# A change to a kernel

A Trainium2 kernel in raw Bass. Each change is traced through the code before it is run; then its result is given, and at the end why.

## The reference

~~~python
import numpy as np
import jax
import jax.numpy as jnp
def _softmax(x, axis=-1):
    return jax.nn.softmax(x, axis=axis)
def _gelu(x):
    return jax.nn.gelu(x, approximate=True)
def _silu(x):
    return jax.nn.silu(x)
def _sigmoid(x):
    return jax.nn.sigmoid(x)
def _layernorm(x, axis=-1, eps=1e-05):
    m = jnp.mean(x, axis=axis, keepdims=True)
    v = jnp.var(x, axis=axis, keepdims=True)
    return (x - m) / jnp.sqrt(v + eps)
def _scatter_add(tgt, idx, src, axis=0):
    return tgt.at[idx].add(src)
def _segment_sum(src, seg, n):
    return jax.ops.segment_sum(src, seg, n)
kernel_name = 'mk_cond_resid_d1_seqx_r2_4806c4'
def setup_inputs(seed: int=0):
    np.random.seed(seed)
    _w = jnp.asarray
    def _rec_inputs():
        import jax
        import jax.numpy as jnp
        _rk = jax.random.key(seed)
        x = 0.000341 + 1 * jax.random.normal(jax.random.fold_in(_rk, 1), (4, 1024, 512), jnp.float32)
        _lenS = 1024 - jax.random.randint(jax.random.fold_in(_rk, 7), (4,), 0, max(1, 1024 // 4) + 1, jnp.int32)
        _lenS2 = 1024 - jax.random.randint(jax.random.fold_in(_rk, 8), (4,), 0, max(1, 1024 // 4) + 1, jnp.int32)
        cond_512 = -0.003599 + 1.01223 * jax.random.normal(jax.random.fold_in(_rk, 11), (4, 256), jnp.float32)
        return (x, cond_512)
    x, cond_512 = _rec_inputs()
    def _L0_cond_setup():
        import jax, jax.numpy as jnp
        import numpy as np
        B, L, D = (8, 1024, 512)
        key = jax.random.key(seed)
        k0, k1, k2, k3 = jax.random.split(key, 4)
        hidden0 = jax.random.normal(k0, (B, D // 2), dtype=jnp.float32)
        hidden1 = jax.random.normal(k1, (B, D // 2), dtype=jnp.float32)
        x = jax.random.normal(k2, (B, L, D), dtype=jnp.float32)
        W = jax.random.normal(k3, (3 * D, D), dtype=jnp.float32) * (1.0 / np.sqrt(3 * D))
        b = jnp.zeros((D,), dtype=jnp.float32)
        return {'hidden0': hidden0, 'hidden1': hidden1, 'x': x, 'W': W, 'b': b}
    _L0_cond_all = _L0_cond_setup()
    _L0_cond_in = {k: v for k, v in _L0_cond_all.items() if k in ('W', 'b')}
    del _L0_cond_all
    return {'x': x, 'cond_512': cond_512, 'L0_cond_W': _L0_cond_in['W'], 'L0_cond_b': _L0_cond_in['b']}
def reference(x, cond_512, L0_cond_W, L0_cond_b):
    import jax
    import jax.numpy as jnp
    def _L0_cond_ref(hidden0, hidden1, x, W, b):
        import jax, jax.numpy as jnp
        import numpy as np
        B, L, D = (8, 1024, 512)
        hidden = jnp.concatenate([hidden0, hidden1], axis=-1)
        x_mean = jnp.mean(x, axis=1, keepdims=True)
        ones_L = jnp.ones((1, L, 1), dtype=x.dtype)
        fused = jnp.concatenate([x, x_mean * ones_L, hidden[:, None, :] * ones_L], axis=-1)
        relation = jax.nn.relu(jnp.einsum('bld,do->blo', fused, W) + b)
        return relation
    x = x + _L0_cond_ref(cond_512, cond_512, x, L0_cond_W, L0_cond_b)
    return x
_drawn_inputs = setup_inputs
def setup_inputs(seed=0):
    import zlib
    import numpy as np
    out = dict(_drawn_inputs(seed))
    spreads = {'L0_cond_b': (0.0, 0.1)}
    factors = {}
    for name, (base, spread) in spreads.items():
        noise = np.random.default_rng([zlib.crc32(name.encode()), seed]).standard_normal(out[name].shape)
        drawn = base * np.exp(spread * noise) if base else spread * noise
        out[name] = jnp.asarray(drawn.astype(out[name].dtype))
    for name, factor in factors.items():
        out[name] = (out[name] * factor).astype(out[name].dtype)
    return out
~~~

## The kernel

This version passes the check below.

~~~python
from contextlib import ExitStack
import concourse.bass as bass
from concourse import mybir
F32 = mybir.dt.float32
F32R = mybir.dt.float32r
BF16 = mybir.dt.bfloat16
ALU = mybir.AluOpType
ACT = mybir.ActivationFunctionType
P = 128
Q = 32
NQ = P // Q
NL = 512
HL = NL // 2
LB = NL // Q
XT_BANKS = 2
Y_BANKS = 4
SLOTS = 4
RING = 4
WARM = 14
def build(nc, x, cond, w, bvec, out):
    B, L, D = x.shape
    C = cond.shape[1]
    NK = D // P
    H = L // NL
    G = B * H
    CK = C // P
    LAST = G - 1
    assert D == NK * P and D == NQ * NK * Q and H == 2 and w.shape == (3 * D, D) and 2 * C == D
    assert NK % XT_BANKS == 0 and NK == Y_BANKS == RING
    pieces = [(0, l, HL, k) for l in (0, HL) for k in range(NK)]
    pieces += [(g, 0, NL, k) for g in range(1, G) for k in range(NK)]
    def pieces_to(g):
        return NK * g + NK * (g > 0 if isinstance(g, int) else 1)
    tiles = [(g, 0, NL, t) for g in range(LAST) for t in range(NK)]
    tiles += [(LAST, l, HL, t) for l in (0, HL) for t in range(NK)]
    def steps_of_x(n):
        g, _l, _nl, t = tiles[n]
        if g == 0:
            return 2 if t < NK // 2 else 0
        return 1 if g + SLOTS - 1 < G else 0
    xv = x.rearrange("b (h lb lm) (j e) -> (b h) j lm lb e", h=H, lm=Q, j=NQ)
    ov = out.rearrange("b (h lb lm) (j e) -> (b h) j lm lb e", h=H, lm=Q, j=NQ)
    wv = w[0:2 * D, :].rearrange("(s j k m) o -> s j m k o", s=2, j=NQ, m=Q)
    w3v = w[2 * D:3 * D, :].rearrange("(r p k) o -> r p k o", r=2, k=CK)
    cv = cond.rearrange("b (p k) -> p b k", k=CK)
    def by_tile(rows):
        return rows.rearrange("p (j t m) -> p t j m", j=NQ, t=NK)
    def as_tiles(rows):
        return rows.rearrange("p t (j m) -> p t j m", j=NQ)
    with ExitStack() as ctx:
        def sb(name, shape, dt=F32):
            return ctx.enter_context(nc.sbuf_tensor(name, shape, dt))
        def psum(name, shape):
            return ctx.enter_context(nc.psum_tensor(name, shape, F32))
        def sem(name):
            return ctx.enter_context(nc.semaphore(name))
        xa = sb("xa", [P, G, LB, P])
        w1 = sb("w1", [P, NK, D])
        w2 = sb("w2", [P, NK, D])
        w3 = sb("w3", [P, 2, CK, D])
        w3sum = sb("w3sum", [P, CK, D])
        w2x = sb("w2x", [P, NK, D])
        ones = sb("ones", [P, P])
        w1h = sb("w1h", [P, NK, NK, P], F32R)
        w1l = sb("w1l", [P, NK, NK, P], F32R)
        xh = sb("xh", [P, SLOTS, NK, NL], F32R)
        xl = sb("xl", [P, SLOTS, NK, NL], F32R)
        relu_t = sb("relu_t", [P, RING, NL])
        back = sb("back", [P, RING, LB, Q])
        cond_c = sb("cond_c", [P, B, CK])
        cond_t = sb("cond_t", [P, CK, NQ, Q])
        b_row = sb("b_row", [P, D])
        xsum = sb("xsum", [P, G + 1, NK])
        bsum = sb("bsum", [P, NK])
        const_row = sb("const_row", [P, P])
        bias_row = sb("bias_row", [P, P])
        bias = sb("bias", [P, B, NK, Q])
        warm = sb("warm", [P, NL], BF16)
        act_warm = sb("act_warm", [P, 1])
        ps_xt = psum("ps_xt", [P, XT_BANKS, NL])
        ps_y = psum("ps_y", [P, Y_BANKS, NL])
        ps_b = psum("ps_b", [P, D])
        x0_landed = [sem(f"x0_landed{h}") for h in range(2)]
        x_landed = [sem(f"x_landed{h}") for h in range(H)]
        w1_landed = [sem(f"w1_landed{k}") for k in range(2)]
        w1_q23_landed = [sem(f"w1_q23_landed{k}") for k in range(2)]
        w2_landed, w3_landed, small_landed = sem("w2_landed"), sem("w3_landed"), sem("small_landed")
        stored = sem("stored")
        warm_zeroed, cond_zeroed, ones_set = sem("warm_zeroed"), sem("cond_zeroed"), sem("ones_set")
        w1h_ready, w1l_ready, w3_added = sem("w1h_ready"), sem("w1l_ready"), sem("w3_added")
        cond_spread, const_summed, const_ready = sem("cond_spread"), sem("const_summed"), sem("const_ready")
        halves_summed, bsum_ready = sem("halves_summed"), sem("bsum_ready")
        w2x_ready, w2x_paired, w2x_summed = sem("w2x_ready"), sem("w2x_paired"), sem("w2x_summed")
        mean_done, bias_summed, bias_ready = sem("mean_done"), sem("bias_summed"), sem("bias_ready")
        xt_ready, xh_ready, xl_ready = sem("xt_ready"), sem("xh_ready"), sem("xl_ready")
        y_ready, y_saved, relu_done = sem("y_ready"), sem("y_saved"), sem("relu_done")
        turned_back, added = sem("turned_back"), sem("added")
        def load_x0(eng, half):
            lbs = slice(half * LB // 2, (half + 1) * LB // 2)
            for j in range(NQ):
                eng.dma_start(xa[Q * j:Q * j + Q, 0, lbs], xv[0, j, :, lbs]).then_inc(x0_landed[half], 16)
        def load_w1(eng, half, quadrants, landed):
            ks = slice(half * NK // 2, (half + 1) * NK // 2)
            for j in quadrants:
                eng.dma_start(w1[Q * j:Q * j + Q, ks], wv[0, j, :, ks]).then_inc(landed[half], 16)
        block = ctx.enter_context(nc.Block())
        @block.sync
        def _(sp):
            def load_x(g, h):
                for j in range(NQ):
                    sp.dma_start(xa[Q * j:Q * j + Q, g], xv[g, j]).then_inc(x_landed[h], 16)
            load_x0(sp, 0)
            load_w1(sp, 1, range(0, 2), w1_landed)
            load_x0(sp, 1)
            load_x(1, 1)
            sp.dma_start(cond_c[:], cv).then_inc(small_landed, 16)
            sp.dma_start(b_row[:], bvec.partition_broadcast(P)).then_inc(small_landed, 16)
            for j in range(NQ):
                sp.dma_start(w2[Q * j:Q * j + Q], wv[1, j]).then_inc(w2_landed, 16)
            for r in range(2):
                sp.dma_start(w3[:, r], w3v[r]).then_inc(w3_landed, 16)
            load_x(2, 0)
            with sp.Fori(1, B - 1) as b:
                sp.wait_ge(x_landed[1], 16 * NQ * b)
                load_x(H * b + 1, 1)
                sp.wait_ge(x_landed[0], 16 * NQ * b)
                load_x(H * b + 2, 0)
            sp.wait_ge(x_landed[1], 16 * NQ * (B - 1))
            load_x(LAST, 1)
            with sp.Fori(0, LAST) as g:
                sp.wait_ge(added, NK * g + NK)
                for j in range(NQ):
                    sp.dma_start(ov[g, j], xa[Q * j:Q * j + Q, g]).then_inc(stored, 16)
            for half in range(2):
                sp.wait_ge(added, NK * (LAST + half + 1))
                lbs = slice(half * LB // 2, (half + 1) * LB // 2)
                for j in range(NQ):
                    sp.dma_start(ov[LAST, j, :, lbs], xa[Q * j:Q * j + Q, LAST, lbs]).then_inc(stored, 16)
            sp.wait_ge(stored, 16 * NQ * (G + 1))
        @block.gpsimd
        def _(pool):
            load_w1(pool, 0, range(2, NQ), w1_q23_landed)
            load_w1(pool, 1, range(2, NQ), w1_q23_landed)
            nc.gpsimd.memset(cond_t[:], 0.0).then_inc(cond_zeroed, 1)
            for k in range(NK):
                pool.wait_ge(w1_landed[k // 2], 16 * NQ // 2)
                pool.wait_ge(w1_q23_landed[k // 2], 16 * NQ // 2)
                pool.wait_ge(w1h_ready, k + 1)
                nc.gpsimd.tensor_tensor(as_tiles(w1l[:, k]), by_tile(w1[:, k]), as_tiles(w1h[:, k]),
                                        ALU.subtract).then_inc(w1l_ready, 1)
            def mean_terms(b):
                for n in range(2):
                    pool.wait_ge(w2x_ready, NK * b + 2 * n + 2)
                    nc.gpsimd.tensor_tensor(w2x[:, 2 * n], w2x[:, 2 * n], w2x[:, 2 * n + 1], ALU.add
                                            ).then_inc(w2x_paired, 1)
                pool.wait_ge(w2x_paired, 2 * b + 2)
                nc.gpsimd.tensor_tensor(w2x[:, 0], w2x[:, 0], w2x[:, 2], ALU.add).then_inc(w2x_summed, 1)
            def residual(g, t, n, lbs=slice(0, LB)):
                pool.wait_ge(turned_back, n)
                rows = xa[:, g, lbs, Q * t:Q * t + Q]
                nc.gpsimd.tensor_tensor(rows, rows, back[:, t % RING, 0:lbs.stop - lbs.start], ALU.add).then_inc(added, 1)
            pool.wait_ge(small_landed, 16 * 2)
            pool.wait_ge(cond_zeroed, 1)
            for j in range(NQ):
                nc.gpsimd.tensor_copy(cond_t[:, :, j, 0:B], cond_c[:].rearrange("p b k -> p k b")).then_inc(cond_spread, 1)
            pool.wait_ge(w3_landed, 16 * 2)
            nc.gpsimd.tensor_tensor(w3sum[:], w3[:, 0], w3[:, 1], ALU.add).then_inc(w3_added, 1)
            mean_terms(0)
            for t in range(NK):
                residual(0, t, t + 1)
            mean_terms(1)
            with pool.Fori(1, B - 1) as b:
                for t in range(NK):
                    residual(H * b - 1, t, NK * (H * b - 1) + t + 1)
                for t in range(NK):
                    residual(H * b, t, NK * H * b + t + 1)
                mean_terms(b + 1)
            for n, (g, l, nl, t) in enumerate(tiles):
                if g >= G - H - 1:
                    residual(g, t, n + 1, slice(l // Q, (l + nl) // Q))
        @block.scalar
        def _(act):
            load_w1(act, 0, range(0, 2), w1_landed)
            act.wait_ge(ones_set, 1)
            nc.scalar.activation(act_warm[:], ones[:, 0:1], ACT.Relu)
            def w1_high(k):
                act.wait_ge(w1_landed[k // 2], 16 * NQ // 2)
                act.wait_ge(w1_q23_landed[k // 2], 16 * NQ // 2)
                nc.scalar.activation(as_tiles(w1h[:, k]), by_tile(w1[:, k]), ACT.Copy).then_inc(w1h_ready, 1)
            def x_high(n):
                g, l, nl, k = pieces[n]
                part = g + 1 if g else l // HL
                act.wait_ge(xt_ready, n + 1)
                nc.scalar.activation(xh[:, g % SLOTS, k, l:l + nl], ps_xt[:, n % XT_BANKS, 0:nl], ACT.Copy,
                                     accum_out=xsum[:, part, k:k + 1]).then_inc(xh_ready, 1)
            def mean_row(k):
                nc.scalar.activation(w2x[:, k], w2[:, k], ACT.Copy, scale=bsum[:, k:k + 1]).then_inc(w2x_ready, 1)
            def mean_rows(b):
                act.wait_ge(mean_done, b)
                act.wait_ge(bsum_ready, b + 1)
                for k in range(NK):
                    mean_row(k)
            def save(n):
                act.wait_ge(y_ready, n + 1)
                nc.scalar.activation(relu_t[:, n], ps_y[:, n], ACT.Copy).then_inc(y_saved, 1)
            def relu(n):
                g, l, nl, t = tiles[n]
                products = ps_y[:, t, l:l + nl]
                if g == 0:
                    act.wait_ge(y_saved, n + 1)
                    products = relu_t[:, t]
                else:
                    act.wait_ge(y_ready, n + 1)
                    act.wait_ge(turned_back, n + 1 - RING)
                nc.scalar.activation(relu_t[:, t, 0:nl], products, ACT.Relu,
                                     bias=bias[:, g // H, t, g // H:g // H + 1]).then_inc(relu_done, 1)
            mean_at = [NK + 1] + [NK * H * (b - 1) + NK - 1 for b in range(2, B)]
            for k in range(NK):
                x_high(k)
                w1_high(k)
            for n in range(NK, pieces_to(H)):
                x_high(n)
            act.wait_ge(bsum_ready, 1)
            act.wait_ge(w2_landed, 16 * NQ)
            n_x = pieces_to(H)
            for k in range(NK):
                x_high(n_x + k)
                save(k)
                mean_row(k)
            n_x += NK
            for n, (g, l, nl, t) in enumerate(tiles):
                if n % (H * NK) == 0 and l == 0:
                    act.wait_ge(bias_ready, g // H + 1)
                relu(n)
                for _n in range(steps_of_x(n)):
                    x_high(n_x)
                    n_x += 1
                if n in mean_at:
                    mean_rows(mean_at.index(n) + 1)
        @block.vector
        def _(dve):
            def turn_x(n):
                g, l, nl, k = pieces[n]
                if k == 0:
                    if g == 0:
                        dve.wait_ge(x0_landed[l // HL], 16 * NQ)
                    else:
                        dve.wait_ge(x_landed[g % H], 16 * NQ * ((g + 1) // H))
                if n >= XT_BANKS:
                    dve.wait_ge(xl_ready, n + 1 - XT_BANKS)
                nc.vector.transpose(ps_xt[:, n % XT_BANKS, 0:nl],
                                    xa[:, g, l // Q:(l + nl) // Q, Q * k:Q * k + Q]).then_inc(xt_ready, 1)
            def x_low(n):
                g, l, nl, k = pieces[n]
                dve.wait_ge(xh_ready, n + 1)
                nc.vector.tensor_tensor(xl[:, g % SLOTS, k, l:l + nl], ps_xt[:, n % XT_BANKS, 0:nl],
                                        xh[:, g % SLOTS, k, l:l + nl], ALU.subtract).then_inc(xl_ready, 1)
            def turn_back(n):
                g, l, nl, t = tiles[n]
                dve.wait_ge(relu_done, n + 1)
                if n >= RING:
                    dve.wait_ge(added, n + 1 - RING)
                nc.vector.transpose(back[:, t, 0:nl // Q], relu_t[:, t, 0:nl].rearrange("p (lb om) -> p lb om", om=Q)
                                    ).then_inc(turned_back, 1)
            def batch_sum(b):
                if b == 0:
                    nc.vector.tensor_tensor(xsum[:, 1], xsum[:, 0], xsum[:, 1], ALU.add).then_inc(halves_summed, 1)
                    dve.wait_ge(halves_summed, 1)
                else:
                    dve.wait_ge(w2x_ready, NK * b)
                nc.vector.tensor_tensor(bsum[:], xsum[:, H * b + 1], xsum[:, H * b + 2], ALU.add).then_inc(bsum_ready, 1)
            def sum_bias(b):
                dve.wait_ge(mean_done, b + 1)
                for j in range(NQ):
                    rows, cols = slice(Q * j, Q * j + Q), slice(P * j, P * j + P)
                    nc.vector.scalar_tensor_tensor(out=bias_row[rows], in0=ps_b[rows, cols], scalar=1.0 / L, in1=const_row[rows],
                                                   op0=ALU.mult, op1=ALU.add).then_inc(bias_summed, 1)
                dve.wait_ge(bias_summed, NQ * (b + 1))
                nc.vector.transpose(bias[:, b], bias_row[:].rearrange("p (t b) -> p t b", b=Q)).then_inc(bias_ready, 1)
            def turn_and_split(first, end):
                for n in range(first, end):
                    early = n + 1 < end and pieces[n + 1][3] > 0
                    if early:
                        turn_x(n + 1)
                    x_low(n)
                    if n + 1 < end and not early:
                        turn_x(n + 1)
            nc.vector.memset(warm[:], 0.0).then_inc(warm_zeroed, 1)
            nc.vector.memset(ones[:], 1.0).then_inc(ones_set, 1)
            turn_x(0)
            turn_and_split(0, pieces_to(H))
            batch_sum(0)
            turn_x(pieces_to(H))
            turn_and_split(pieces_to(H), pieces_to(H + 1))
            dve.wait_ge(const_summed, 1)
            dve.wait_ge(small_landed, 16 * 2)
            for j in range(NQ):
                rows, cols = slice(Q * j, Q * j + Q), slice(P * j, P * j + P)
                nc.vector.tensor_tensor(const_row[rows], ps_b[rows, cols], b_row[rows, cols], ALU.add).then_inc(const_ready, 1)
            n_x = pieces_to(H + 1)
            dve.wait_ge(const_ready, NQ)
            sum_bias(0)
            turn_x(n_x)
            for n, (g, l, nl, t) in enumerate(tiles):
                turn_back(n)
                if n % (H * NK) == H * NK - 1 and g // H + 1 < B:
                    sum_bias(g // H + 1)
                for _n in range(steps_of_x(n)):
                    if n_x + 1 < len(pieces):
                        turn_x(n_x + 1)
                    x_low(n_x)
                    n_x += 1
                    g_next = pieces[n_x - 1][0]
                    if n_x == pieces_to(g_next + 1) and g_next % H == H - 1:
                        batch_sum(g_next // H)
        @block.tensor
        def _(pe):
            pe.wait_ge(warm_zeroed, 1)
            for _n in range(WARM):
                nc.tensor.matmul(ps_b[:], warm[:, 0:P], warm[:], start=True, stop=True)
            def mm(t, ls, lhs, rhs, start=False, stop=False):
                return nc.tensor.matmul(ps_y[:, t, ls], lhs, rhs, start=start, stop=stop, skip_group_check=True)
            def product(slot, k, t, ls=slice(0, NL)):
                mm(t, ls, w1h[:, k, t], xh[:, slot, k, ls], start=(k == 0))
                mm(t, ls, w1h[:, k, t], xl[:, slot, k, ls])
                return mm(t, ls, w1l[:, k, t], xh[:, slot, k, ls], stop=(k == NK - 1))
            def tile(g, slot, t):
                for k in range(NK):
                    if t == 0:
                        pe.wait_ge(xl_ready, pieces_to(g) + k + 1)
                    last = product(slot, k, t)
                last.then_inc(y_ready, 1)
            def mean_bias(b):
                pe.wait_ge(w2x_summed, b + 1)
                nc.tensor.matmul(ps_b[:], ones[:], w2x[:, 0], start=True, stop=True).then_inc(mean_done, 1)
            for half in range(2):
                ls = slice(half * HL, (half + 1) * HL)
                for k in range(NK):
                    pe.wait_ge(xl_ready, NK * half + k + 1)
                    if half == 0:
                        pe.wait_ge(w1h_ready, k + 1)
                    for t in range(NK):
                        mm(t, ls, w1h[:, k, t], xh[:, 0, k, ls], start=(half == 0 and k == 0))
                        mm(t, ls, w1h[:, k, t], xl[:, 0, k, ls])
            for t in range(NK):
                for k in range(NK):
                    if t == 0:
                        pe.wait_ge(w1l_ready, k + 1)
                    last = mm(t, slice(0, NL), w1l[:, k, t], xh[:, 0, k], stop=(k == NK - 1))
                last.then_inc(y_ready, 1)
            pe.wait_ge(cond_spread, NQ)
            pe.wait_ge(w3_added, 1)
            for k in range(CK):
                last = nc.tensor.matmul(ps_b[:], cond_t[:, k].rearrange("p j b -> p (j b)"), w3sum[:, k],
                                        start=(k == 0), stop=(k == CK - 1))
            last.then_inc(const_summed, 1)
            for t in range(NK):
                pe.wait_ge(y_saved, t + 1)
                tile(1, 1, t)
                if t == 1:
                    pe.wait_ge(const_ready, NQ)
                    mean_bias(0)
            def even_group(b):
                for t in range(NK):
                    pe.wait_ge(relu_done, NK * (H * b - 1) + t + 1)
                    tile(H * b, (H * b) % SLOTS, t)
                    if t == 2:
                        pe.wait_ge(bias_ready, b)
                        mean_bias(b)
            with pe.Fori(1, B - 1) as b:
                even_group(b)
                for t in range(NK):
                    pe.wait_ge(relu_done, NK * H * b + t + 1)
                    tile(H * b + 1, (H * b + 1) % SLOTS, t)
            even_group(B - 1)
            for n, (g, l, nl, t) in enumerate(tiles):
                if g == LAST:
                    pe.wait_ge(relu_done, n + 1 - Y_BANKS)
                    for k in range(NK):
                        if n == NK * LAST:
                            pe.wait_ge(xl_ready, pieces_to(g) + k + 1)
                        last = product(g % SLOTS, k, t, slice(l, l + nl))
                    last.then_inc(y_ready, 1)
_INS = ['x', 'cond_512', 'L0_cond_W', 'L0_cond_b']
_OUTS = [((4, 1024, 512), 'float32')]
def kernel(**inputs):
    import numpy as _np
    import concourse.bacc as _bacc
    from concourse import mybir as _mybir
    from concourse.bass_utils import run_bass_kernel_spmd as _run
    nc = _bacc.Bacc("TRN2", target_bir_lowering=False, num_devices=1)
    arrays, args = {}, []
    for name in _INS:
        a = _np.ascontiguousarray(inputs[name])
        arrays[f"in_{name}_dram"] = a
        args.append(nc.dram_tensor(f"in_{name}_dram", a.shape, _mybir.dt.from_np(a.dtype), kind="ExternalInput").ap())
    for i, (shape, dtype) in enumerate(_OUTS):
        dt = _mybir.dt.from_np(_np.dtype(dtype))
        args.append(nc.dram_tensor(f"out_{i}_dram", shape, dt, kind="ExternalOutput").ap())
    build(nc, *args)
    r = _run(nc, [arrays], core_ids=[0])
    return r.results[0]["out_0_dram"]
~~~

## The check

Each version is built for the chip and then run in the instruction-level simulator with its race detector on. The run must end, and the outputs must be finite and agree with the reference within bounds. A version can fail by a data race, a semaphore race, a deadlock, NaN or inf, wrong values, a read of memory that it has not written, or a refusal by the build. The simulator fills memory that was never written with NaN and refuses most reads of bytes that still belong to an earlier tile.

## Change 1, to the kernel above

~~~diff
--- before.py
+++ after.py
@@ -15,7 +15,8 @@
 XT_BANKS = 2
 Y_BANKS = 4
 SLOTS = 4
-RING = 4
+RELU_RING = 8
+BACK_RING = 4
 WARM = 14
 def build(nc, x, cond, w, bvec, out):
     B, L, D = x.shape
@@ -26,18 +27,18 @@
     CK = C // P
     LAST = G - 1
     assert D == NK * P and D == NQ * NK * Q and H == 2 and w.shape == (3 * D, D) and 2 * C == D
-    assert NK % XT_BANKS == 0 and NK == Y_BANKS == RING
+    assert NK % XT_BANKS == 0 and NK == Y_BANKS == BACK_RING and RELU_RING == H * NK
     pieces = [(0, l, HL, k) for l in (0, HL) for k in range(NK)]
     pieces += [(g, 0, NL, k) for g in range(1, G) for k in range(NK)]
     def pieces_to(g):
         return NK * g + NK * (g > 0 if isinstance(g, int) else 1)
     tiles = [(g, 0, NL, t) for g in range(LAST) for t in range(NK)]
     tiles += [(LAST, l, HL, t) for l in (0, HL) for t in range(NK)]
-    def steps_of_x(n):
+    def steps_of_x(n, ahead):
+        return 1 if SLOTS <= tiles[n][0] + ahead < G else 0
+    def relu_slot(n):
         g, _l, _nl, t = tiles[n]
-        if g == 0:
-            return 2 if t < NK // 2 else 0
-        return 1 if g + SLOTS - 1 < G else 0
+        return g % H * NK + t
     xv = x.rearrange("b (h lb lm) (j e) -> (b h) j lm lb e", h=H, lm=Q, j=NQ)
     ov = out.rearrange("b (h lb lm) (j e) -> (b h) j lm lb e", h=H, lm=Q, j=NQ)
     wv = w[0:2 * D, :].rearrange("(s j k m) o -> s j m k o", s=2, j=NQ, m=Q)
@@ -59,14 +60,14 @@
         w2 = sb("w2", [P, NK, D])
         w3 = sb("w3", [P, 2, CK, D])
         w3sum = sb("w3sum", [P, CK, D])
-        w2x = sb("w2x", [P, NK, D])
+        w2x = sb("w2x", [P, D])
         ones = sb("ones", [P, P])
         w1h = sb("w1h", [P, NK, NK, P], F32R)
         w1l = sb("w1l", [P, NK, NK, P], F32R)
         xh = sb("xh", [P, SLOTS, NK, NL], F32R)
         xl = sb("xl", [P, SLOTS, NK, NL], F32R)
-        relu_t = sb("relu_t", [P, RING, NL])
-        back = sb("back", [P, RING, LB, Q])
+        relu_t = sb("relu_t", [P, RELU_RING, NL])
+        back = sb("back", [P, BACK_RING, LB, Q])
         cond_c = sb("cond_c", [P, B, CK])
         cond_t = sb("cond_t", [P, CK, NQ, Q])
         b_row = sb("b_row", [P, D])
@@ -79,7 +80,8 @@
         act_warm = sb("act_warm", [P, 1])
         ps_xt = psum("ps_xt", [P, XT_BANKS, NL])
         ps_y = psum("ps_y", [P, Y_BANKS, NL])
-        ps_b = psum("ps_b", [P, D])
+        ps_const = psum("ps_const", [P, D])
+        ps_mean = psum("ps_mean", [P, D])
         x0_landed = [sem(f"x0_landed{h}") for h in range(2)]
         x_landed = [sem(f"x_landed{h}") for h in range(H)]
         w1_landed = [sem(f"w1_landed{k}") for k in range(2)]
@@ -90,7 +92,7 @@
         w1h_ready, w1l_ready, w3_added = sem("w1h_ready"), sem("w1l_ready"), sem("w3_added")
         cond_spread, const_summed, const_ready = sem("cond_spread"), sem("const_summed"), sem("const_ready")
         halves_summed, bsum_ready = sem("halves_summed"), sem("bsum_ready")
-        w2x_ready, w2x_paired, w2x_summed = sem("w2x_ready"), sem("w2x_paired"), sem("w2x_summed")
+        w2x_step = sem("w2x_step")
         mean_done, bias_summed, bias_ready = sem("mean_done"), sem("bias_summed"), sem("bias_ready")
         xt_ready, xh_ready, xl_ready = sem("xt_ready"), sem("xh_ready"), sem("xl_ready")
         y_ready, y_saved, relu_done = sem("y_ready"), sem("y_saved"), sem("relu_done")
@@ -148,35 +150,21 @@
                 pool.wait_ge(w1h_ready, k + 1)
                 nc.gpsimd.tensor_tensor(as_tiles(w1l[:, k]), by_tile(w1[:, k]), as_tiles(w1h[:, k]),
                                         ALU.subtract).then_inc(w1l_ready, 1)
-            def mean_terms(b):
-                for n in range(2):
-                    pool.wait_ge(w2x_ready, NK * b + 2 * n + 2)
-                    nc.gpsimd.tensor_tensor(w2x[:, 2 * n], w2x[:, 2 * n], w2x[:, 2 * n + 1], ALU.add
-                                            ).then_inc(w2x_paired, 1)
-                pool.wait_ge(w2x_paired, 2 * b + 2)
-                nc.gpsimd.tensor_tensor(w2x[:, 0], w2x[:, 0], w2x[:, 2], ALU.add).then_inc(w2x_summed, 1)
             def residual(g, t, n, lbs=slice(0, LB)):
                 pool.wait_ge(turned_back, n)
                 rows = xa[:, g, lbs, Q * t:Q * t + Q]
-                nc.gpsimd.tensor_tensor(rows, rows, back[:, t % RING, 0:lbs.stop - lbs.start], ALU.add).then_inc(added, 1)
+                nc.gpsimd.tensor_tensor(rows, rows, back[:, t, 0:lbs.stop - lbs.start], ALU.add).then_inc(added, 1)
             pool.wait_ge(small_landed, 16 * 2)
             pool.wait_ge(cond_zeroed, 1)
             for j in range(NQ):
                 nc.gpsimd.tensor_copy(cond_t[:, :, j, 0:B], cond_c[:].rearrange("p b k -> p k b")).then_inc(cond_spread, 1)
             pool.wait_ge(w3_landed, 16 * 2)
             nc.gpsimd.tensor_tensor(w3sum[:], w3[:, 0], w3[:, 1], ALU.add).then_inc(w3_added, 1)
-            mean_terms(0)
-            for t in range(NK):
-                residual(0, t, t + 1)
-            mean_terms(1)
-            with pool.Fori(1, B - 1) as b:
+            with pool.Fori(0, LAST) as g:
                 for t in range(NK):
-                    residual(H * b - 1, t, NK * (H * b - 1) + t + 1)
-                for t in range(NK):
-                    residual(H * b, t, NK * H * b + t + 1)
-                mean_terms(b + 1)
+                    residual(g, t, NK * g + t + 1)
             for n, (g, l, nl, t) in enumerate(tiles):
-                if g >= G - H - 1:
+                if g == LAST:
                     residual(g, t, n + 1, slice(l // Q, (l + nl) // Q))
         @block.scalar
         def _(act):
@@ -193,50 +181,43 @@
                 act.wait_ge(xt_ready, n + 1)
                 nc.scalar.activation(xh[:, g % SLOTS, k, l:l + nl], ps_xt[:, n % XT_BANKS, 0:nl], ACT.Copy,
                                      accum_out=xsum[:, part, k:k + 1]).then_inc(xh_ready, 1)
-            def mean_row(k):
-                nc.scalar.activation(w2x[:, k], w2[:, k], ACT.Copy, scale=bsum[:, k:k + 1]).then_inc(w2x_ready, 1)
-            def mean_rows(b):
-                act.wait_ge(mean_done, b)
-                act.wait_ge(bsum_ready, b + 1)
-                for k in range(NK):
-                    mean_row(k)
             def save(n):
                 act.wait_ge(y_ready, n + 1)
-                nc.scalar.activation(relu_t[:, n], ps_y[:, n], ACT.Copy).then_inc(y_saved, 1)
+                nc.scalar.activation(relu_t[:, relu_slot(n)], ps_y[:, n], ACT.Copy).then_inc(y_saved, 1)
             def relu(n):
                 g, l, nl, t = tiles[n]
-                products = ps_y[:, t, l:l + nl]
+                products, slot = ps_y[:, t, l:l + nl], relu_slot(n)
                 if g == 0:
                     act.wait_ge(y_saved, n + 1)
-                    products = relu_t[:, t]
+                    products = relu_t[:, slot]
                 else:
                     act.wait_ge(y_ready, n + 1)
-                    act.wait_ge(turned_back, n + 1 - RING)
-                nc.scalar.activation(relu_t[:, t, 0:nl], products, ACT.Relu,
+                    if n >= RELU_RING:
+                        act.wait_ge(turned_back, n + 1 - RELU_RING)
+                if n % (H * NK) == 0 and l == 0:
+                    act.wait_ge(bias_ready, g // H + 1)
+                nc.scalar.activation(relu_t[:, slot, 0:nl], products, ACT.Relu,
                                      bias=bias[:, g // H, t, g // H:g // H + 1]).then_inc(relu_done, 1)
-            mean_at = [NK + 1] + [NK * H * (b - 1) + NK - 1 for b in range(2, B)]
             for k in range(NK):
                 x_high(k)
                 w1_high(k)
-            for n in range(NK, pieces_to(H)):
+            n_x = pieces_to(H + 1) + 1
+            for n in range(NK, n_x):
+                if n == pieces_to(H) - 1:
+                    save(0)
+                if n == n_x - 1:
+                    for t in range(1, NK):
+                        save(t)
                 x_high(n)
-            act.wait_ge(bsum_ready, 1)
-            act.wait_ge(w2_landed, 16 * NQ)
-            n_x = pieces_to(H)
-            for k in range(NK):
-                x_high(n_x + k)
-                save(k)
-                mean_row(k)
-            n_x += NK
-            for n, (g, l, nl, t) in enumerate(tiles):
-                if n % (H * NK) == 0 and l == 0:
-                    act.wait_ge(bias_ready, g // H + 1)
-                relu(n)
-                for _n in range(steps_of_x(n)):
+            for n in range(len(tiles)):
+                early = n < pieces_to(SLOTS) - pieces_to(H + 1)
+                if early and n != 1:
                     x_high(n_x)
                     n_x += 1
-                if n in mean_at:
-                    mean_rows(mean_at.index(n) + 1)
+                relu(n)
+                for _n in range(steps_of_x(n, 2)):
+                    x_high(n_x)
+                    n_x += 1
         @block.vector
         def _(dve):
             def turn_x(n):
@@ -258,22 +239,30 @@
             def turn_back(n):
                 g, l, nl, t = tiles[n]
                 dve.wait_ge(relu_done, n + 1)
-                if n >= RING:
-                    dve.wait_ge(added, n + 1 - RING)
-                nc.vector.transpose(back[:, t, 0:nl // Q], relu_t[:, t, 0:nl].rearrange("p (lb om) -> p lb om", om=Q)
+                if n >= BACK_RING:
+                    dve.wait_ge(added, n + 1 - BACK_RING)
+                nc.vector.transpose(back[:, t, 0:nl // Q], relu_t[:, relu_slot(n), 0:nl].rearrange("p (lb om) -> p lb om", om=Q)
                                     ).then_inc(turned_back, 1)
-            def batch_sum(b):
+            def mean_terms(b):
                 if b == 0:
                     nc.vector.tensor_tensor(xsum[:, 1], xsum[:, 0], xsum[:, 1], ALU.add).then_inc(halves_summed, 1)
+                    dve.wait_ge(w2_landed, 16 * NQ)
                     dve.wait_ge(halves_summed, 1)
                 else:
-                    dve.wait_ge(w2x_ready, NK * b)
+                    dve.wait_ge(mean_done, b)
+                    dve.wait_ge(w2x_step, NK * b)
                 nc.vector.tensor_tensor(bsum[:], xsum[:, H * b + 1], xsum[:, H * b + 2], ALU.add).then_inc(bsum_ready, 1)
+                dve.wait_ge(bsum_ready, b + 1)
+                nc.vector.tensor_scalar(w2x[:], w2[:, 0], bsum[:, 0:1], None, ALU.mult).then_inc(w2x_step, 1)
+                for k in range(1, NK):
+                    dve.wait_ge(w2x_step, NK * b + k)
+                    nc.vector.scalar_tensor_tensor(out=w2x[:], in0=w2[:, k], scalar=bsum[:, k:k + 1], in1=w2x[:],
+                                                   op0=ALU.mult, op1=ALU.add).then_inc(w2x_step, 1)
             def sum_bias(b):
                 dve.wait_ge(mean_done, b + 1)
                 for j in range(NQ):
                     rows, cols = slice(Q * j, Q * j + Q), slice(P * j, P * j + P)
-                    nc.vector.scalar_tensor_tensor(out=bias_row[rows], in0=ps_b[rows, cols], scalar=1.0 / L, in1=const_row[rows],
+                    nc.vector.scalar_tensor_tensor(out=bias_row[rows], in0=ps_mean[rows, cols], scalar=1.0 / L, in1=const_row[rows],
                                                    op0=ALU.mult, op1=ALU.add).then_inc(bias_summed, 1)
                 dve.wait_ge(bias_summed, NQ * (b + 1))
                 nc.vector.transpose(bias[:, b], bias_row[:].rearrange("p (t b) -> p t b", b=Q)).then_inc(bias_ready, 1)
@@ -289,35 +278,39 @@
             nc.vector.memset(ones[:], 1.0).then_inc(ones_set, 1)
             turn_x(0)
             turn_and_split(0, pieces_to(H))
-            batch_sum(0)
-            turn_x(pieces_to(H))
-            turn_and_split(pieces_to(H), pieces_to(H + 1))
+            mean_terms(0)
+            n_x = pieces_to(H)
+            turn_x(n_x)
+            turn_and_split(n_x, n_x + 1)
             dve.wait_ge(const_summed, 1)
             dve.wait_ge(small_landed, 16 * 2)
             for j in range(NQ):
                 rows, cols = slice(Q * j, Q * j + Q), slice(P * j, P * j + P)
-                nc.vector.tensor_tensor(const_row[rows], ps_b[rows, cols], b_row[rows, cols], ALU.add).then_inc(const_ready, 1)
-            n_x = pieces_to(H + 1)
+                nc.vector.tensor_tensor(const_row[rows], ps_const[rows, cols], b_row[rows, cols], ALU.add).then_inc(const_ready, 1)
             dve.wait_ge(const_ready, NQ)
             sum_bias(0)
-            turn_x(n_x)
+            turn_x(n_x + 1)
+            turn_and_split(n_x + 1, pieces_to(SLOTS))
+            mean_terms(1)
+            n_x = pieces_to(SLOTS)
             for n, (g, l, nl, t) in enumerate(tiles):
+                if t == 0 and g % H == H - 1 and g < LAST:
+                    sum_bias(g // H + 1)
                 turn_back(n)
-                if n % (H * NK) == H * NK - 1 and g // H + 1 < B:
-                    sum_bias(g // H + 1)
-                for _n in range(steps_of_x(n)):
-                    if n_x + 1 < len(pieces):
+                for _n in range(steps_of_x(n, 3)):
+                    if t == 0:
+                        turn_x(n_x)
+                    if t < NK - 1:
                         turn_x(n_x + 1)
                     x_low(n_x)
                     n_x += 1
-                    g_next = pieces[n_x - 1][0]
-                    if n_x == pieces_to(g_next + 1) and g_next % H == H - 1:
-                        batch_sum(g_next // H)
+                if g + SLOTS - 1 < G and g > 0 and g % H == 0 and t == NK - 1:
+                    mean_terms(g // H + 1)
         @block.tensor
         def _(pe):
             pe.wait_ge(warm_zeroed, 1)
             for _n in range(WARM):
-                nc.tensor.matmul(ps_b[:], warm[:, 0:P], warm[:], start=True, stop=True)
+                nc.tensor.matmul(ps_mean[:], warm[:, 0:P], warm[:], start=True, stop=True)
             def mm(t, ls, lhs, rhs, start=False, stop=False):
                 return nc.tensor.matmul(ps_y[:, t, ls], lhs, rhs, start=start, stop=stop, skip_group_check=True)
             def product(slot, k, t, ls=slice(0, NL)):
@@ -331,8 +324,8 @@
                     last = product(slot, k, t)
                 last.then_inc(y_ready, 1)
             def mean_bias(b):
-                pe.wait_ge(w2x_summed, b + 1)
-                nc.tensor.matmul(ps_b[:], ones[:], w2x[:, 0], start=True, stop=True).then_inc(mean_done, 1)
+                pe.wait_ge(w2x_step, NK * b + NK)
+                nc.tensor.matmul(ps_mean[:], ones[:], w2x[:], start=True, stop=True).then_inc(mean_done, 1)
             for half in range(2):
                 ls = slice(half * HL, (half + 1) * HL)
                 for k in range(NK):
@@ -348,17 +341,16 @@
                         pe.wait_ge(w1l_ready, k + 1)
                     last = mm(t, slice(0, NL), w1l[:, k, t], xh[:, 0, k], stop=(k == NK - 1))
                 last.then_inc(y_ready, 1)
-            pe.wait_ge(cond_spread, NQ)
-            pe.wait_ge(w3_added, 1)
-            for k in range(CK):
-                last = nc.tensor.matmul(ps_b[:], cond_t[:, k].rearrange("p j b -> p (j b)"), w3sum[:, k],
-                                        start=(k == 0), stop=(k == CK - 1))
-            last.then_inc(const_summed, 1)
             for t in range(NK):
                 pe.wait_ge(y_saved, t + 1)
                 tile(1, 1, t)
-                if t == 1:
-                    pe.wait_ge(const_ready, NQ)
+                if t == 0:
+                    pe.wait_ge(cond_spread, NQ)
+                    pe.wait_ge(w3_added, 1)
+                    for k in range(CK):
+                        last = nc.tensor.matmul(ps_const[:], cond_t[:, k].rearrange("p j b -> p (j b)"), w3sum[:, k],
+                                                start=(k == 0), stop=(k == CK - 1))
+                    last.then_inc(const_summed, 1)
                     mean_bias(0)
             def even_group(b):
                 for t in range(NK):
~~~

### Trace

**Step 1. The hunks.**
- Constants: `RING` splits into `RELU_RING = 8` and `BACK_RING = 4`.
- `steps_of_x(n, ahead)` is rewritten, and `relu_slot(n) = g % H * NK + t` is new.
- SBUF: `w2x` shrinks to `[P, D]` and `relu_t` grows to 8 slots.
- PSUM: `ps_b` becomes `ps_const` and `ps_mean`.
- Semaphores: `w2x_ready`, `w2x_paired` and `w2x_summed` become `w2x_step`.
- Pool: `mean_terms` goes, and residuals run as one `Fori(0, LAST)` plus the last group.
- ACT: `mean_row` goes, saves and early `x_high` calls move, and `relu` waits on `turned_back` with `RELU_RING`.
- DVE: `mean_terms` now builds `w2x`, and `sum_bias` and the piece work are re-placed.
- PE: warm and mean matmuls use `ps_mean`, and the const matmuls move after tile 4.

**Step 2. Sizes.** B=4, G=8, NK=4, LAST=7. Pieces: g0 has 0..7, and `pieces_to` gives 8, 12, 16, 20, ..., 36. Tiles: 0..27 are whole, 28..31 are group 7 with l=0, 32..35 are group 7 with l=256.

**Step 3. Space.** PSUM is 2+4+1+1 = 8 banks, exactly the eight per partition. SBUF in bytes: xa 65536; w1, w2, w3 8192 each; w3sum 4096; w2x 2048; ones 512; w1h, w1l 8192 each; xh, xl 32768 each; relu_t 16384; back 8192; cond_t 1024; b_row 2048; const_row and bias_row 512 each; bias 2048; warm 1024; cond_c, xsum, bsum and act_warm 196. The sum is 210628. The Trainium skill's SBUF page gives about 208 KiB usable, so it fits with about 2200 to spare.

**Step 4. New DVE operands.** `tensor_scalar(w2x[:], w2[:, 0], bsum[:, 0:1], None, ALU.mult)` is fp32 in SBUF with a `[P, 1]` scalar, and all partitions start at 0. `scalar_tensor_tensor` with `in1=w2x[:]` and output `w2x[:]` reads and writes each element in place. Do reads follow their writes? `w2` has `dve.wait_ge(w2_landed, 16 * NQ)`, `bsum` has `bsum_ready, b + 1`, and each k has `w2x_step, NK * b + k`. Reuse of `w2x` against the matmul is closed by `mean_done, b`. The product with `ones` sums the same terms as before.

**Step 5. Does the start of the schedule move?** ACT runs `x_high(4..10)`, `save(0)`, then `x_high(11)`. `save(0)` needs `y_ready` 1, which PE gives after `xl_ready` 8 and `w1l_ready` 4, neither needing piece 11. DVE finishes `x_low(11)`, then `mean_terms(0)`, then piece 12, and waits `const_summed`. PE's tile 4 needs `y_saved` 1 and `xl_ready` 12, both present, then does const and `mean_bias(0)` with `w2x_step` 4. `sum_bias(0)` follows. Saves 1..3 precede `x_high(16)` and need only `y_ready` 4. Then come `x_high(17)`, relu 0, relu 1, `x_high(18)`, relu 2, `x_high(19)`, relu 3. DVE reaches `x_low(19)` and `mean_terms(1)`, whose `mean_done` 1 is met.

**Step 6. The middle.** `steps_of_x(n, 2)` on ACT is 1 for g=2..5: pieces 20..35 after relus 8..23. On DVE, `ahead` 3 gives g=1..4: the same pieces at tiles 4..19. At n=4, `sum_bias(1)` needs `mean_done` 2. PE reaches it after tile 10, needing `relu_done` 7 and `w2x_step` 8; relus 4..6 need no turned_back. Then `turn_back(4)`, `turn_x(20)`, `turn_x(21)` and `x_low(20)` wait on `x_high(20)`, which follows relu 8; that needs `bias_ready` 2 and `turned_back` 1, both met. At n=12, `sum_bias(2)` needs PE tile 18 and relu 14, which needs `turned_back` 7, met. At n=20, `sum_bias(3)` needs tile 26 and relu 22, which needs `turned_back` 15, met. No cycle appears.

**Step 7. Slots of xh and xl.** `x_high(20)` overwrites slot 0 after relu 8 waited `y_ready` 9, so group 0's products have ended. `x_high(24)` on slot 1 follows relu 12. `x_low` follows `xh_ready`. These are ordered. `xsum` parts for b=2 are 5 and 6, written by pieces 20..27 before `mean_terms(2)` at n=11.

**Step 8. PSUM users.** `ps_mean` is rewritten only after `bias_ready, b` on PE. `ps_const` is written once and read after `const_summed`. `ps_y` keeps its `y_saved` and `relu_done` waits.

**Step 9. The relu_t ring.** The guard is
`act.wait_ge(turned_back, n + 1 - RELU_RING)`.
It supposes that the slot's former user is tile n-8. Relu 8 takes slot 0 and waits for `turned_back` 1, which is tile 0: right. Relu 20 takes slot 4 and waits 13, which is tile 12: right. Relu 28 (g=7, t=0) takes slot 4 and waits 21, which is tile 20: right. And relu 32? `tiles[32]` is (7, 256, 256, 0), so `relu_slot(32) = 7 % 2 * 4 + 0 = 4`, the slot of tile 28. Both write `relu_t[:, 4, 0:256]`. The wait is `turned_back` 25, which covers only tile 24. The needed count is 29.

**Step 10. Does some other path order relu 32 after `turn_back(28)`?** Relu 32 also waits `y_ready` 33. PE's tile 32 waits `relu_done` 29, an ACT increment, and `xl_ready` 36 only at n=28, given by DVE at tile 19. The `bias_ready` wait is skipped since l is 256. ACT has no x_high left after relu 24 and never waits on `added`. `turn_back(28)` reads `relu_t[:, 4, 0:256]` after `relu_done` 29 and after `added` 25, the Pool's progress. So DVE may still be reading when ACT writes; the Trainium skill's overview says engines run in parallel and synchronize only through semaphores. Tiles 33, 34 and 35 repeat this with tiles 29, 30 and 31.

**Step 11. The remaining ring.** `back[:, t]` keeps distance 4: `turn_back(32)` waits `added` 29, which is tile 28. `residual` waits `turned_back` n+1. The last group's stores count `added` 32 and 36. These hold.

**Step 12. Weighing.** Everything up to tile 31 is ordered. The last group's second half reuses the slots of its first half at distance four, while the wait assumes eight. The write by ACT and the read by DVE on slots 4..7 of `relu_t` have no ordering edge on any schedule, so the race detector should report it. Wrong values are only possible if DVE lags, and rank behind. The forecast is a data race on `relu_t`.

Verdict before the run: it fails with a data race (chance of passing: 4 in 100).

### Result

The version failed with a data race.

~~~text
RaceCondition: Single-core race (core 0)
WRITE(relu_t) without proper synchronization with prior op READ(relu_t) which is DVE instruction #148, but this WRITE is only synchronized with DVE instructions through #144.
Prior Instruction I-870 : DVE StreamTranspose wait:S[added]>=25 out=[dt.float32@back_set:[[2048, 128], [1, 256]]] in=[dt.float32@relu_t_set+2048:[[4096, 128], [1, 256]]]  update:S[turned_back]++1
Current Instruction I-543 : ACT Activation wait:S[turned_back]>=25 out=[dt.float32@relu_t_set+2048:[[4096, 128], [1, 256]]] in=[dt.float32@ps_y_set+256:[[2048, 128], [1, 256]], dt.float32@bias_set+387:[[512, 128], [1, 1]], 1, 0] func=ActivationFunctionType.Relu  update:S[relu_done]++1
~~~

## Trying a fix

Step 9 found this fault. The ACT write at `relu_t_set+2048` (slot 4), `ps_y_set+256`, waiting `turned_back` 25, is relu 32; DVE #148, waiting `added` 25, is `turn_back(28)`. Tiles 32 to 35 need distance `NK`, so counts 29 to 32.

~~~diff
--- before.py
+++ after.py
@@ -194,5 +194,5 @@
                     act.wait_ge(y_ready, n + 1)
                     if n >= RELU_RING:
-                        act.wait_ge(turned_back, n + 1 - RELU_RING)
+                        act.wait_ge(turned_back, n + 1 - (NK if l else RELU_RING))
                 if n % (H * NK) == 0 and l == 0:
                     act.wait_ge(bias_ready, g // H + 1)
~~~

Only tiles 32 to 35 have a nonzero `l` here, so their waits become 29 to 32, exactly the turns of tiles 28 to 31. Each turn needs its own earlier relu and `added` 25 to 28, which Pool reaches from earlier turns, so no cycle arises. No storage is added. `back` and `ps_y` keep counts at distance four. A second fault could only hide in the last few instructions, and none appears, so a pass is likely. Chance of passing: 95 in 100.

The patched version passed the check.

The pass confirms that waits of 29 to 32 order the second-half relus; it does not show which other waits are needed, and the patched version was not run on a chip. The patch cures the fault and keeps the deeper ring. Tiles 32 to 35 reuse their slots at distance four by `relu_slot`, so the deeper ring gives them no more distance than before. The try's sentence that a second fault could only hide in the last few instructions was too strong: the first run stopped at the race, before its outputs were compared, so wrong values from an earlier tile could have been hidden too. The pass settles that. Untested, another place is the columns: `l:l + nl` of `relu_t` in both `relu` and `turn_back`, under the old count.

## Why change 1 failed

The deciding rule: a write must be ordered after the last read of the bytes that it overwrites. Of the waits that relu 32 has here, only `turned_back` can give that order, so its count must reach at least the slot's last reader, which follows from `return g % H * NK + t` and the split of group 7 in `tiles`. Engines synchronize only through semaphores (the Trainium skill's overview). Before the change, slot `t` also repeated at distance four, and `act.wait_ge(turned_back, n + 1 - RING)` counted by four.

A chip has the same hazard: if DVE lags, tile 32's values enter tile 28's output.

The trace in hindsight. The forecast was right. Step 9 decided it, and step 10 closed the other paths.

Two steps are false in a word. Step 6 says that `turn_back(4)`, `turn_x(20)`, `turn_x(21)` and `x_low(20)` "wait on `x_high(20)`", but only `x_low(20)` does: `turn_back(4)` waits on `relu_done` and `added`, the two `turn_x` calls wait on `xl_ready`, and `x_high(20)` itself waits for `turn_x(20)`. The order and the conclusion of that step stand. Step 8 says "`ps_mean` is rewritten only after `bias_ready, b` on PE", but `mean_bias(0)`, after tile 4, rewrites the warm-up result with no `bias_ready` wait. That is harmless, since only PE has touched the bank by then.

The byte sum 210628, the piece counts and the wait counts of the middle recount correctly. The patched version, with the same start-up, `mean_terms` and PSUM layout, settles the space and deadlock doubts for the check. Races of tiles 33 to 35 with tiles 29 to 31 follow by the same arithmetic; the message does not name them.

To carry over. When a ring is deepened and its wait counts back by the ring size, compute the slot of every tile from the new formula, split tail tiles included, and check that the last earlier user of the same bytes is at least that many tiles back, or that some other wait orders it.
